# A change to a kernel

A Trainium2 kernel in raw Bass. Each change is traced through the code before it is run; then its result is given, and at the end why.

## The inputs

From the reference program:

~~~python
kernel_name = 'mk_lm_tower_d1_tok_ids1024_r4_df337a'
~~~

The reference program's inputs, by name, type and shape:

~~~text
x: int32 [8, 512]
L0_tok_weight: float32 [8000, 256]
L0_attn_w_aq: float32 [256, 8, 128]
L0_attn_w_ak: float32 [256, 8, 128]
L0_attn_w_av: float32 [256, 8, 128]
L0_attn_w_ao: float32 [8, 128, 256]
L0_ffn_Wr: float32 [256, 8]
L0_ffn_W1: float32 [8, 256, 1024]
L0_ffn_b1: float32 [8, 1024]
L0_ffn_W2: float32 [8, 1024, 256]
L0_ffn_b2: float32 [8, 256]
~~~

## The kernel

This version passes the check below. Parts that the changes do not touch are left out, as marked.

~~~python
import concourse.bass as bass
from concourse import mybir
from concourse.alu_op_type import AluOpType as ALU
from contextlib import ExitStack
F32 = mybir.dt.float32
F32R = mybir.dt.float32r
BF16 = mybir.dt.bfloat16
I32 = mybir.dt.int32
ACT = mybir.ActivationFunctionType
AX = mybir.AxisListType
P = 128
B, T, M = 8, 512, 256
H, D = 8, 128
VOCAB = 8000
N = B * T
TB = T // P
KT = M // P
NB = N // P
E, DI, TOPK = 8, 1024, 1024
EPS = 1e-5
ROWS = [(3, 0, 0, 0), (2, 1, 0, 512), (0, 1, 384, 896), (1, 0, 0, 1024)]
P_COL = {ib: col for ib, _, _, col in ROWS}
# ... lines 23 to 25 left out
T_FILLS = [([(2, 2), (2, 3), (3, 3)], 896), ([(0, 0), (0, 1), (0, 2), (0, 3)], 0),
           ([(1, 1), (1, 2), (1, 3)], 512)]
V_SLOT = {0: [0, 1], 1: [2], 2: [3], 3: [4], 4: [5], 5: [6], 6: [7], 7: []}
def build_attention(nc, a, ident, h2, x2, wr, shared):
    ctx = ExitStack()
    with ctx:
        def sb(name, shape, dt=F32):
            return ctx.enter_context(nc.sbuf_tensor(name, shape, dt))
# ... lines 34 to 39 left out
        neg_half = sb("neg_half", [P, TB])
# ... lines 41 to 50 left out
        xT = [sb(f"xT_{p}", [P, KT, T], F32R) for p in ("hi", "lo")]
# ... lines 52 to 74 left out
        def after(eng, name, count):
            if isinstance(count, int) and count <= 0:
                return
            eng.wait_ge(s[name], count)
# ... lines 79 to 92 left out
        def _(sp):
# ... lines 94 to 104 left out
            def store_h2(b):
                after(sp, "r_evac", b + 1)
                sp.dma_start(out_b[:, bass.ds(b * TB, TB), :], h2[:]).then_inc(s["h2_out"], 16)
# ... lines 108 to 124 left out
        def _(pool):
            nc.gpsimd.memset(neg_half[:], -0.5).then_inc(s["consts"], 1)
# ... lines 127 to 152 left out
            def norm(b, h, ks):
                alone(pool)
                for k in ks:
                    ib, _, _, col = ROWS[k]
                    pr = prob[:, h % 2, col:col + (ib + 1) * P]
                    nc.gpsimd.tensor_scalar(pr, pr, row_inv[:, h % 2, k:k + 1], 1.0,
                                            ALU.mult, ALU.mult).then_inc(s["norm_done"], 1)
            def add(b, h, x):
# ... lines 161 to 170 left out
                nc.gpsimd.tensor_tensor(cos[:], cos[:], sin[:], ALU.add).then_inc(s[f"{x}_add"], 1)
            def low(b, h, x):
                n = b * H + h
                cos, out = (q_cos, qT) if x == "q" else (k_cos, kT)
                after(pool, f"{x}_hi", n + 1)
                nc.gpsimd.tensor_tensor(out[1][:, h % 2, :], cos[:], out[0][:, h % 2, :].bitcast(F32),
                                        ALU.subtract).then_inc(s[f"{x}_lo"], 1)
# ... lines 178 to 206 left out
        def _(act):
            def hi_of(out, in_, name):
                nc.scalar.activation(out, in_, ACT.Copy).then_inc(s[name], 1)
# ... lines 210 to 216 left out
            def exp(b, h, k):
                n = b * H + h
                ib, bk, pc, col = ROWS[k]
# ... lines 220 to 222 left out
                nc.scalar.activation(pr, pr, ACT.Exp,
                                     bias=row_min[:, h % 2, k:k + 1], scale=-1.0,
                                     accum_out=row_sum[:, h % 2, k:k + 1]).then_inc(s["exp_done"], 1)
            def t_high(b, h, f):
                n = b * H + h
                pairs, col = T_FILLS[f]
# ... lines 229 to 294 left out
        def _(dve):
# ... lines 296 to 335 left out
            def t_low(b, h, f):
                n = b * H + h
                pairs, col = T_FILLS[f]
# ... lines 339 to 341 left out
            def minimum(b, h, k):
                n = b * H + h
                ib, bk, pc, col = ROWS[k]
                w = (ib + 1) * P
                nc.vector.tensor_tensor_reduce(prob[:, h % 2, col:col + w], s_ps[bk][:, pc:pc + w],
                                               mask_row[:, T - w:T], scale=-1.0 / D, scalar=3e38,
                                               op0=ALU.add, op1=ALU.min,
                                               accum_out=row_min[:, h % 2, k:k + 1])\
# ... lines 350 to 374 left out
            def normalise2(b, blocks):
# ... lines 376 to 378 left out
                for tb in blocks:
                    nc.vector.tensor_scalar(
                        x2[:, bass.ds(b * TB + tb, 1), :].rearrange("p o m -> p (o m)"),
                        h2[:, tb, :], mean_var2[:, tb, 0:1], rstd2[:, tb:tb + 1],
                        ALU.subtract, ALU.mult).then_inc(s["x2_ready"], 1)
# ... lines 384 to 460 left out
        def _(pe):
            PARTS = [(0, 0), (0, 1), (1, 0)]
# ... lines 463 to 490 left out
            def values(b, h, i):
# ... lines 492 to 494 left out
                products(proj_ps[i][:], [([t[:, kt, jb * P:(jb + 1) * P] for t in xT],
                                          [w[:, kt, g * 512:(g + 1) * 512] for w in w_qkv["v"]])
                                         for kt in range(KT)]).then_inc(s["v_proj"], 1)
            def scores(b, h, ks):
                n = b * H + h
                for k in ks:
                    ib, bk, pc, _ = ROWS[k]
# ... lines 502 to 506 left out
            def turn(b, h, f):
                n = b * H + h
                after(pe, "o_lo" if f == 1 else "t_lo", n if f == 1 else 3 * n + f // 2)
                for c, (jb, ib) in enumerate(T_FILLS[f][0]):
                    col = P_COL[ib] + jb * P
                    last = nc.tensor.transpose(t_ps[f][:, c * P:(c + 1) * P],
                                               prob[:, h % 2, col:col + P], ident[:])
# ... lines 514 to 591 left out
LIST_A = 32
CH = TOPK // P
HALF = 512
DT = DI // P
ROW = M + E
def build_middle(nc, a, ident, h2, x2, wr, score, score_rows, shared):
    ctx = ExitStack()
    with ctx:
        def sb(name, shape, dt=F32):
            return ctx.enter_context(nc.sbuf_tensor(name, shape, dt))
        def ps(name, shape=(P, 512)):
            return ctx.enter_context(nc.psum_tensor(name, list(shape), F32))
        NG = NB // TB
        EB = NB // 16
        top, total_e = sb("r_top", [P, NB]), sb("r_total", [P, NB])
        logit = sb("r_logit", [P, NB, E])
        stats, mean_var = sb("r_stats", [P, TB, 6]), sb("r_mean_var", [P, TB, 2])
        rstd, neg_half = sb("r_rstd", [P, TB]), sb("r_neg_half", [P, TB])
        groups_f, groups = sb("groups_f", [P, 2, P]), sb("groups", [P, 2, P], BF16)
        expert_i, expert_f = sb("expert_i", [P, E, P // E], I32), sb("expert_f", [P, P])
        own_i, own_f = sb("own_i", [P, 1], I32), sb("own_f", [P, 1])
        x2_flat = x2[:].rearrange("p b m -> p (b m)")
        taken = [0]
        def from_x2(size):
            taken[0] += size
            return x2_flat[:, taken[0] - size:taken[0]]
# ... lines 618 to 634 stand in the diff
        place_a, place_b = sb("place_a", [P, E, NB], I32), sb("place_b", [P, E, NB], I32)
        at_a, at_b = sb("at_a", [P, E, NB], BF16), sb("at_b", [P, E, NB], BF16)
        iota_i = sb("iota_i", [P, LIST_A], I32)
        iota32 = sb("iota32", [P, LIST_A], BF16)
        blk_i = sb("blk_i", [P, NB], I32)
        blk_no = sb("blk_no", [P, NB], BF16)
        tok_i = sb("tok_i", [P, 1], I32)
        tok_no = sb("tok_no", [P, 1])
        hot_a = sb("hot_a", [P, NB, LIST_A], BF16)
        hot_b = sb("hot_b", [P, NB, 3, LIST_A], BF16)
        list_tok = sb("list_tok", [LIST_A, LIST_A])
        list_f = sb("list_f", [LIST_A, LIST_A])
        tokens = [sb(f"tokens{e}", [P, CH], I32) for e in range(E)]
        raw1, raw2 = sb("raw1", [P, KT, DI]), sb("raw2", [P, DT, M])
        w1 = [[sb(f"w1_{i}{p}", [P, KT, DI], F32R) for p in ("hi", "lo")] for i in range(2)]
        w2 = [[sb(f"w2_{i}{p}", [P, DT, M], F32R) for p in ("hi", "lo")] for i in range(2)]
        b1_rows = sb("b1_rows", [E * DT, P])
        b1 = sb("b1", [P, E * DT])
        b1_e = [sb(f"b1_e{i}", [P, DT]) for i in range(2)]
        b2 = from_x2(E * M).rearrange("p (e m) -> p e m", m=M)
        got = [from_x2(CH * ROW).rearrange("p (c m) -> p c m", m=ROW) for i in range(2)]
        gate = [sb(f"gate{i}", [P, CH]) for i in range(2)]
        xT = [[sb(f"e_xT{i}{p}", [P, KT, TOPK], F32R) for p in ("hi", "lo")] for i in range(2)]
        hid = sb("hid", [P, 2, HALF])
        hT = [sb(f"hT_{p}", [P, 4, HALF], F32R) for p in ("hi", "lo")]
        y = [sb(f"y{i}", [P, TB, M]) for i in range(2)]
        up_ps = [ps("up0"), ps("up1")]
        y_ps = [[ps("y00"), ps("y01")], [ps("y10"), ps("y11")]]
        x_ps, l_ps = ps("x_ps"), ps("l_ps")
        r_xT = [y[i][:].rearrange("p (k t) m -> p k (t m)", k=KT) for i in range(2)]
        r_lT = [hid[0:E, i, :] for i in range(2)]
        r_x_ps = y_ps
# ... lines 667 to 673 stand in the diff
        block = ctx.enter_context(nc.Block())
        def after(eng, name, count):
            if isinstance(count, int) and count <= 0:
                return
            eng.wait_ge(s[name], count)
        def alone(eng):
            eng.sem_inc(s["e_apart"], 1)
        STEPS = 2 * DT
        RING = 4
        LAG = 2
# ... lines 684 to 691 stand in the diff
                after(sp, "w_lo2", 2 * e)
                sp.dma_start(raw1[:], a["w1"][e].rearrange("(t p) n -> p t n", p=P))\
                    .then_inc(s["raw_in"], 16)
                sp.dma_start(raw2[:], a["w2"][e].rearrange("(t p) m -> p t m", p=P))\
                    .then_inc(s["raw_in"], 16)
            sp.dma_start(groups_f[:], a["groups"][:, :, :]).then_inc(s["c_in"], 16)
            sp.dma_start(b1_rows[:], a["b1"].rearrange("e (t p) -> (e t) p", p=P))\
                .then_inc(s["c_in"], 16)
            load(0)
            sp.wait_ge(s["x2_ready"], NB)
            sp.dma_start(a["rows"].rearrange("(b p) m -> p b m", p=P)[:, NB - TB:NB, 0:M],
                         x2[:, NB - TB:NB, :]).then_inc(s["x2_out"], 16)
# ... lines 704 to 708 left out
            sp.dma_start(b2, a["b2"].rearrange("(o e) m -> o e m", o=1).to_broadcast([P, E, M]))\
                .then_inc(s["b2_in"], 16)
            experts(sp, lambda e, i, more, more2: load(e + 1) if more else None)
            for half in range(2):
                sp.wait_ge(s[f"added{half}"], 16 * TB * E)
        @block.gpsimd
        def _(pool):
            nc.gpsimd.memset(neg_half[:], -0.5).then_inc(s["r_const"], 1)
            nc.gpsimd.iota(expert_i[:], [[1, E], [0, P // E]], base=0, channel_multiplier=0)\
                .then_inc(s["c_const"], 1)
            nc.gpsimd.iota(tok_i[:], [[1, 1]], base=0, channel_multiplier=1)\
                .then_inc(s["c_const"], 1)
            pool.wait_ge(s["r_const"], 1)
            pool.wait_ge(s["r_aggr"], 1)
            nc.gpsimd.tensor_scalar(rstd[:], mean_var[:, :, 1], EPS, None, ALU.add)\
                .then_inc(s["r_eps"], 1)
            pool.wait_ge(s["r_eps"], 1)
            nc.gpsimd.tensor_tensor(rstd[:], rstd[:], neg_half[:], ALU.pow)\
                .then_inc(s["r_rstd"], 1)
            nc.gpsimd.iota(iota_i[:], [[1, LIST_A]], base=0, channel_multiplier=0)\
                .then_inc(s["c_const"], 1)
# ... lines 730 to 740 stand in the diff
                after(pool, "gate_ready", e - 1)
                alone(pool)
                for c in range(CH):
                    pool.indirect_dma_start(got[i][:, c, :], None, a["rows"][:, :],
                                            bass.IndirectOffsetOnAxis(tokens[e][:, c:c + 1], 0))\
                        .then_inc(s[f"rows_in{c // TB}{i}"], 16)
            def add(e, i, half):
# ... lines 748 to 751 left out
                for c in range(TB):
                    nc.gpsimd.tensor_scalar(y[half][:, c, :], y[half][:, c, :],
                                            gate[i][:, TB * half + c:TB * half + c + 1], 1.0,
                                            ALU.mult, ALU.mult).then_inc(s["y_gated"], 1)
# ... lines 756 to 758 left out
                for c in range(TB):
                    after(pool, "y_gated", TB * u + c + 1)
                    alone(pool)
                    pool.indirect_dma_start(a["out"][:, :],
                                            bass.IndirectOffsetOnAxis(
                                                tokens[e][:, TB * half + c:TB * half + c + 1], 0),
                                            y[half][:, c, :], None, compute_op=ALU.add)\
# ... lines 766 to 771 left out
            def body(e, i, more, more2):
                if e > 0:
                    add(e - 1, 1 - i, 1)
                if more2:
                    gather(e + 2, i)
                add(e, i, 0)
            experts(pool, body)
            add(E - 1, 1, 1)
        @block.vector
        def _(dve):
            step = [0]
            def chained(ins):
                step[0] += 1
                ins.then_inc(s["c_step"], 1)
                dve.wait_ge(s["c_step"], step[0])
# ... lines 787 to 792 left out
            def first_low(which, half):
                raw, w = ((raw1, w1), (raw2, w2))[which]
                n = (KT, DT)[which] // 2
                rows = slice(half * n, (half + 1) * n)
                dve.wait_ge(s["w_hi0"], 2 * which + half + 1)
                last = nc.vector.tensor_tensor(w[0][1][:, rows, :], raw[:, rows, :],
                                               w[0][0][:, rows, :].bitcast(F32), ALU.subtract)
                if half:
                    last.then_inc(s["w_lo2"], 1)
            for tb in range(TB):
                last = nc.vector.bn_stats(stats[:, tb, :], h2[:, tb, :])
            chained(last)
# ... lines 805 to 809 left out
            dve.wait_ge(s["r_rstd"], 1)
            for tb in range(TB):
                nc.vector.tensor_scalar(x2[:, NB - TB + tb, :], h2[:, tb, :], mean_var[:, tb, 0:1],
                                        rstd[:, tb:tb + 1], ALU.subtract, ALU.mult)\
                    .then_inc(s["x2_ready"], 1)
            for g in range(2, NG):
                copy_half(g)
                if g == 2:
                    dve.wait_ge(s["c_in"], 32)
                    dve.wait_ge(s["c_const"], 2)
                    nc.vector.tensor_scalar(own_i[:], tok_i[:], 4, None, ALU.logical_shift_right)
                    nc.vector.tensor_copy(tok_no[:], tok_i[:])
                    chained(nc.vector.tensor_copy(expert_f[:],
                                                  expert_i[:].rearrange("p e j -> p (e j)")))
                    chained(nc.vector.tensor_copy(own_f[:], own_i[:]))
                    chained(nc.vector.tensor_scalar(expert_f[:], expert_f[:], own_f[:, 0:1], None,
                                                    ALU.is_equal))
                    nc.vector.tensor_copy(groups[:, 0, :], expert_f[:])
                    nc.vector.tensor_tensor(groups[:, 1, :], expert_f[:], groups_f[:, 1, :], ALU.mult)\
                        .then_inc(s["c_groups"], 1)
                if g == 3:
# ... lines 831 to 837 stand in the diff
                    first_low((g - 4) // 2, g % 2)
            dve.wait_ge(s["r_logits_done"], NG)
            chained(nc.vector.tensor_reduce(top[:], r_l_ps, AX.X, ALU.max))
            nc.vector.tensor_tensor(logit[:], r_l_ps, top[:].unsqueeze(2).to_broadcast([P, NB, E]),
                                    ALU.subtract).then_inc(s["r_exp"], 1)
            dve.wait_ge(s["r_exp"], 2)
            chained(nc.vector.tensor_reduce(total_e[:], logit[:], AX.X, ALU.add))
            chained(nc.vector.reciprocal(total_e[:], total_e[:]))
            nc.vector.tensor_tensor(score[:].rearrange("p e b -> p b e"), logit[:],
                                    total_e[:].unsqueeze(2).to_broadcast([P, NB, E]), ALU.mult)\
                .then_inc(s["r_score"], 1)
            nc.vector.tensor_tensor(score_rows[:], logit[:],
                                    total_e[:].unsqueeze(2).to_broadcast([P, NB, E]), ALU.mult)\
# ... lines 851 to 861 stand in the diff
                                                       cand[:, k:k + 1].bitcast(F32), None,
# ... lines 863 to 925 stand in the diff
            def write_list(e, i):
                after(dve, "listed", e + 1)
                nc.vector.tensor_copy(list_tok[:], l_ps[0:LIST_A, 0:LIST_A]).then_inc(s["l_chain"], 1)
                dve.wait_ge(s["l_chain"], e * 3 + (chain0 + 2))
                nc.vector.scalar_tensor_tensor(list_f[:], l_ps[0:LIST_A, LIST_A:2 * LIST_A], float(P),
                                               list_tok[:], ALU.mult, ALU.add)\
                    .then_inc(s["l_chain"], 1)
                dve.wait_ge(s["l_chain"], e * 3 + (chain0 + 3))
                for q in range(P // LIST_A):
                    last = nc.vector.tensor_copy(
                        tokens[e][q * LIST_A:(q + 1) * LIST_A, :],
                        list_f[:].rearrange("a (c q) -> a q c", q=P // LIST_A)[:, q, :])
                last.then_inc(s["tok_ready"], 1)
            def low(out, in_, hi, name):
                nc.vector.tensor_tensor(out, in_, hi.bitcast(F32), ALU.subtract)\
                    .then_inc(s[name], 1)
            def split_weights(e, i, which):
                raw, w = ((raw1, w1), (raw2, w2))[which]
                after(dve, "w_hi2", 2 * (e - 1) + which + 1)
                low(w[i][1][:], raw[:], w[i][0][:], "w_lo2")
            def first_bias(e, i):
                after(dve, "b1_ready", e + 1)
                after(dve, "h_hi", STEPS * (e - 1))
                nc.vector.tensor_scalar(b1_e[i][:], b1[:, bass.ds(e * DT, DT)], 1.0, None, ALU.mult)\
                    .then_inc(s["b1_ready"], 1)
            def gates(e, i):
# ... lines 952 to 954 left out
                nc.vector.tensor_scalar(gate[i][:],
                                        got[i][:, :, bass.ds(e + M, 1)].rearrange("p c o -> p (c o)"),
                                        1.0, None, ALU.mult).then_inc(s["gate_ready"], 1)
            def xt_low(e, i, f):
# ... lines 959 to 965 stand in the diff
                dve.wait_ge(s["b2_in"], 16)
                after(dve, f"added{half}", 16 * TB * e)
                for k in range(2):
                    nc.vector.tensor_tensor(
                        y[half][:, 2 * k:2 * k + 2, :],
                        y_ps[half][k][:].rearrange("p (c m) -> p c m", m=M),
# ... lines 972 to 979 stand in the diff
                xt_low(0, 0, f)
            def body(e, i, more, more2):
                for t in range(STEPS):
# ... lines 983 to 992 left out
                    low(hT[1][:, t % RING, :], hid[:, t % 2, :],
                        hT[0][:, t % RING, :], "h_lo")
                    if t == LAG and not (isinstance(e, int) and e == 0):
                        results(e - 1, 1)
                    if t == DT + LAG:
                        results(e, 0)
# ... lines 999 to 1005 stand in the diff
                            first_bias(e + 1, 1 - i)
                        if t in (6, 8):
                            split_weights(e + 1, 1 - i, (t - 6) // 2)
            experts(dve, body)
            results(E - 1, 1)
        @block.scalar
        def _(act):
            def hi_of(out, in_, name):
                nc.scalar.activation(out, in_, ACT.Copy).then_inc(s[name], 1)
            def split_weights(e, i, which):
                raw, w = ((raw1, w1), (raw2, w2))[which]
                after(act, "raw_in", 32 * (e + 1))
                after(act, "down_done", STEPS * (e - 1))
                hi_of(w[i][0][:], raw[:], "w_hi2")
            def xt_high(e, i, f):
# ... lines 1021 to 1027 stand in the diff
                rows = slice(half * n, (half + 1) * n)
                act.wait_ge(s["raw_in"], 32)
                hi_of(w[0][0][:, rows, :], raw[:, rows, :], "w_hi0")
            for g in range(NG + 1):
                if g < NG:
# ... lines 1033 to 1035 left out
                    nc.scalar.activation(r_xT[g % 2][:, 0, :], r_x_ps[g % 2][0][:], ACT.Copy)\
                        .then_inc(s["r_copy0"], 1)
                if g >= 1:
# ... lines 1039 to 1042 left out
                    nc.scalar.activation(r_lT[u % 2], r_lT_ps[u % 2], ACT.Copy)\
                        .then_inc(s["r_lT"], 1)
                if 3 <= g < 7:
# ... lines 1046 to 1051 stand in the diff
                after(act, "b1_ready", e + 2)
                for t in range(STEPS):
                    k = e * STEPS + t
# ... lines 1055 to 1061 left out
                    nc.scalar.activation(hid[:, t % 2, :], up_ps[t % 2][:], ACT.Gelu, bias=bias)
                    after(act, "down_done", k - (RING - 1))
                    nc.scalar.activation(hT[0][:, t % RING, :], up_ps[t % 2][:], ACT.Gelu,
# ... lines 1065 to 1070 left out
        def _(pe):
            PARTS = [(0, 0), (0, 1), (1, 0)]
            def turn_score():
                for c in range(2):
                    last = nc.tensor.transpose(x_ps[:, c * P:(c + 1) * P],
                                               score[:].rearrange("p e (b c) -> p c (e b)", c=2)[:, c, :],
                                               ident[:])
                last.then_inc(s["turned"], 1)
            def total(which, n):
                return nc.tensor.matmul(l_ps[:, 0:n], groups[:, which, :], count_bf[:, 0:n],
                                        start=True, stop=True)
            pe.wait_ge(s["wr_in"], 16)
            for g in range(NG + 2):
                if g < NG:
                    pe.wait_ge(s["x2_ready"], TB * (g + 1))
                    for kt in range(KT):
                        if g >= 2:
                            pe.wait_ge(s[f"r_copy{kt}"], g - 1)
                        for tb in range(TB):
                            last = nc.tensor.transpose(r_x_ps[g % 2][kt][:, tb * P:(tb + 1) * P],
                                                       x2[:, TB * g + tb, kt * P:(kt + 1) * P],
                                                       ident[:])
                        last.then_inc(s["r_tr"], 1)
                if 1 <= g <= NG:
# ... lines 1095 to 1097 left out
                    for kt in range(KT):
                        pe.wait_ge(s[f"r_copy{kt}"], u + 1)
                        last = nc.tensor.matmul(r_lT_ps[u % 2], wr[:, kt, :], r_xT[u % 2][:, kt, :],
                                                start=kt == 0, stop=kt == KT - 1)
                    last.then_inc(s["r_logitsT"], 1)
                if g >= 2:
                    u = g - 2
                    pe.wait_ge(s["r_lT"], u + 1)
                    for tb in range(TB):
                        last = nc.tensor.transpose(r_l_ps[:, TB * u + tb, :],
                                                   r_lT[u % 2][:, tb * P:(tb + 1) * P],
                                                   ident[0:E, 0:E])
                    last.then_inc(s["r_logits_done"], 1)
                if g == 3:
                    pe.wait_ge(s["c_in"], 32)
                    nc.tensor.transpose(x_ps[:, 0:E * DT], b1_rows[:], ident[0:E * DT, 0:E * DT])\
                        .then_inc(s["b1_tr"], 1)
            pe.wait_ge(s["b1_ready"], 1)
            pe.wait_ge(s["r_score"], 1)
            turn_score()
            pe.wait_ge(s["c_groups"], 1)
            for r in range(ITERATIONS):
# ... lines 1120 to 1130 stand in the diff
            def write_list(e):
                after(pe, "hot_ready", e + 1)
                after(pe, "tok_ready", e)
                for t in range(NB):
                    last = nc.tensor.matmul(l_ps[0:LIST_A, 0:2 * LIST_A], hot_a[:, t, :],
                                            hot_b[:, t, 1:3, :].rearrange("p k b -> p (k b)"),
                                            start=t == 0, stop=t == NB - 1)
                last.then_inc(s["listed"], 1)
# ... lines 1139 to 1147 stand in the diff
                k = e * STEPS + t
                half, dt = divmod(t, DT)
                after(pe, "h_hi", k - 1)
                todo = [(w1[i][x][:, kt, dt * P:(dt + 1) * P],
# ... lines 1152 to 1157 stand in the diff
            def down(e, i, t):
                k = e * STEPS + t
                half, dt = divmod(t, DT)
# ... lines 1161 to 1163 left out
                for c in range(TB):
                    for n, (x, z) in enumerate(PARTS):
                        last = nc.tensor.matmul(
                            y_ps[half][c // 2][:, (c % 2) * M:(c % 2 + 1) * M],
                            hT[x][:, t % RING, c * P:(c + 1) * P], w2[i][z][:, dt, :],
# ... lines 1169 to 1182 stand in the diff
                    up(e, i, t)
                    if t >= LAG:
# ... lines 1185 to 1191 stand in the diff
                    if isinstance(e, int) and e == 0 and t in (2, 3):
                        turn(0, 0, t)
            experts(pe, body)
            for t in range(LAG):
                down(E - 1, 1, STEPS + t - LAG)
def build(nc, a):
    ctx = ExitStack()
    with ctx:
        def sb(name, shape):
            return ctx.enter_context(nc.sbuf_tensor(name, shape, F32))
        score, score_rows = sb("score", [P, E, NB]), sb("score_rows", [P, NB, E])
# ... lines 1203 to 1205 left out
        with (nc.sbuf_tensor("x2", [P, NB, M], F32) as x2, nc.sbuf_tensor("h2", [P, TB, M], F32) as h2,
              nc.sbuf_tensor("wr", [P, KT, E], F32) as wr):
            build_attention(nc, a, ident, h2, x2, wr, shared)
            build_middle(nc, a, ident, h2, x2, wr, score, score_rows, shared)
def kernel(x, L0_tok_weight, L0_attn_w_aq, L0_attn_w_ak, L0_attn_w_av, L0_attn_w_ao,
# ... lines 1211 to 1221 left out
    same = i[None, :] // NB == i[:, None] // NB
    arrays = {
# ... lines 1224 to 1227 left out
        "wr": L0_ffn_Wr, "w1": L0_ffn_W1, "b1": L0_ffn_b1, "w2": L0_ffn_W2, "b2": L0_ffn_b2,
        "rope": rope.astype(np.float32), "ident": np.eye(P, dtype=np.float32),
        "mask": np.where(later, np.float32(1e30), np.float32(0)),
        "groups": np.stack([same, same & later], 1).astype(np.float32),
# ... lines 1232 to 1241 left out
~~~

## The check

Each version is built for the chip and then run in the instruction-level simulator with its race detector on. The run must end, and the outputs must be finite and agree with the reference within bounds. A version can fail by a data race, a semaphore race, a deadlock, NaN or inf, wrong values, a read of memory that it has not written, or a refusal by the build. The simulator fills memory that was never written with NaN and refuses most reads of bytes that still belong to an earlier tile.

## Change 1, to the kernel above

~~~diff
--- before.py
+++ after.py
@@ -618,17 +618,22 @@
         scoreT = sb("scoreT", [P, 2 * P])
         least = sb("least", [P, 1], I32)
         ITERATIONS = 15
-        step_bits = sb("step_bits", [P, ITERATIONS, 3], I32)
+        FUSED = 11
         cand = sb("cand", [P, 3], I32)
+        back = sb("back", [P, ITERATIONS, 3], I32)
+        base3 = sb("base3", [P, 3], I32)
+        high = sb("high", [P, 1], I32)
+        low_cand = sb("low_cand", [P, 3], I32)
+        step_bits = sb("step_bits", [P, 2, 3], I32)
         hits = sb("hits", [P, 3, 2 * P], BF16)
         count_bf = sb("count_bf", [P, 3], BF16)
+        gelu_first = sb("gelu_first", [P, 1])
         enough = sb("enough", [P, 3])
         steps = sb("steps", [P, 1])
-        steps_i = sb("steps_i", [P, 1], I32)
         above, equal = from_x2(2 * P), from_x2(2 * P)
+        before_a, before_e = from_x2(2 * P), from_x2(2 * P)
         chosen = from_x2(2 * P)
-        need = sb("need", [P, 1])
-        base = sb("base", [P, 1])
+        need = sb("need", [P, 2])
         rank = sb("rank", [P, 2, P])
         all_ones = sb("all_ones", [P, 2 * P])
         place = sb("place", [P, E, NB], I32)
@@ -667,7 +672,7 @@
         r_lT_ps = [up_ps[i][0:E, :] for i in range(2)]
         r_l_ps = l_ps[:, 0:NB * E].rearrange("p (b e) -> p b e", e=E)
         names = """r_tr r_copy0 r_copy1 r_logitsT r_lT r_logits_done r_step r_exp r_score r_const r_aggr r_eps
-            r_rstd c_in b2_in c_const c_step c_groups s_step counted totalled marked ranked turned b1_tr b1_ready
+            r_rstd c_in b2_in c_const c_step c_groups s_step counted totalled marked ranked turned b1_tr b1_ready placed hot_b0
             w_hi0 raw_in w_hi2 w_lo2 up_done down_done h_hi h_lo e_xt_tr e_xt_hi e_xt_lo hot_ready listed
             tok_ready rows_in00 rows_in01 rows_in10 rows_in11 gate_ready y_b2 y_gated added0 added1 l_chain e_apart""".split()
         s = {n: ctx.enter_context(nc.semaphore(n)) for n in names} | shared
@@ -684,8 +689,11 @@
         def experts(eng, body):
             for e in range(E):
                 body(e, e % 2, e + 1 < E, e + 2 < E)
-        def wide(x):
-            return x.unsqueeze(2).to_broadcast([P, E, NB])
+        wide_iota = iota32[:].unsqueeze(1).to_broadcast([P, NB, LIST_A])
+        def spread(x, e):
+            return x[:, bass.ds(e, 1), :].rearrange("p o b -> p (o b)").unsqueeze(2)\
+                .to_broadcast([P, NB, LIST_A])
+        first_x_ps = [x_ps, up_ps[1]]
         @block.sync
         def _(sp):
             def load(e):
@@ -730,11 +738,15 @@
             nc.gpsimd.iota(blk_i[:], [[1, NB]], base=0, channel_multiplier=0)\
                 .then_inc(s["c_const"], 1)
             nc.gpsimd.memset(all_ones[:], 1.0).then_inc(s["c_const"], 1)
-            nc.gpsimd.memset(least[:], 0).then_inc(s["c_const"], 1)
-            for r in range(ITERATIONS):
-                for k in range(3):
-                    nc.gpsimd.memset(step_bits[:, r, k:k + 1], (k + 1) << (28 - 2 * r))\
+            for k in range(3):
+                nc.gpsimd.memset(cand[:, k:k + 1], (k + 1) << 28).then_inc(s["c_const"], 1)
+                for z in range(2):
+                    nc.gpsimd.memset(step_bits[:, z, k:k + 1], (k + 1) << (4 - 2 * z))\
                         .then_inc(s["c_const"], 1)
+                for r in range(ITERATIONS):
+                    nc.gpsimd.memset(back[:, r, k:k + 1],
+                                     -(k + 1) << (28 - 2 * r) if r in (FUSED, ITERATIONS - 1)
+                                     else -3 * (k + 1) << (26 - 2 * r)).then_inc(s["c_const"], 1)
             def gather(e, i):
                 after(pool, "tok_ready", e + 1)
                 after(pool, "e_xt_tr", 4 * (e - 1))
@@ -831,7 +843,7 @@
                     dve.wait_ge(s["b1_tr"], 1)
                     nc.vector.tensor_copy(b1[:], x_ps[:, 0:E * DT]).then_inc(s["b1_ready"], 1)
                 if g == 4:
-                    dve.wait_ge(s["c_const"], 6 + 3 * ITERATIONS)
+                    dve.wait_ge(s["c_const"], 5 + 3 * (3 + ITERATIONS))
                     nc.vector.tensor_copy(iota32[:], iota_i[:])
                     chained(nc.vector.tensor_copy(blk_no[:], blk_i[:]))
                 if g >= 4:
@@ -851,11 +863,14 @@
                 .then_inc(s["r_score"], 1)
             dve.wait_ge(s["turned"], 1)
             nc.vector.tensor_copy(scoreT[:], x_ps[:, 0:2 * P]).then_inc(s["s_step"], 1)
+            at = [1]
+            def search_step(ins):
+                at[0] += 1
+                ins.then_inc(s["s_step"], 1)
+            thrice = steps[:].to_broadcast([P, 3])
             for r in range(ITERATIONS):
-                dve.wait_ge(s["s_step"], 4 * r + 1)
-                nc.vector.tensor_tensor(cand[:], step_bits[:, r, :], least[:].to_broadcast([P, 3]),
-                                        ALU.bitwise_or).then_inc(s["s_step"], 1)
-                dve.wait_ge(s["s_step"], 4 * r + 2)
+                delta = float(1 << (28 - 2 * r))
+                dve.wait_ge(s["s_step"], at[0])
                 with nc.allow_low_precision(reason="counts up to 256 are exact in bfloat16"):
                     for k in range(3):
                         last = nc.vector.tensor_scalar(hits[:, k, :], scoreT[:],
@@ -863,63 +878,89 @@
                                                        ALU.is_ge, ALU.add,
                                                        accum_out=count_bf[:, k:k + 1])
                 last.then_inc(s["counted"], 1)
+                if r < FUSED:
+                    search_step(nc.vector.tensor_tensor(base3[:], cand[:], back[:, r, :], ALU.add))
+                elif r != FUSED + 1:
+                    before = cand if r == FUSED else low_cand
+                    search_step(nc.vector.tensor_tensor(base3[:], before[:], back[:, r, :], ALU.add))
                 dve.wait_ge(s["totalled"], r + 1)
-                nc.vector.tensor_scalar(enough[:], l_ps[:, 0:3], float(TOPK), None, ALU.is_ge, ALU.add,
-                                        accum_out=steps[:]).then_inc(s["s_step"], 1)
-                dve.wait_ge(s["s_step"], 4 * r + 3)
-                nc.vector.tensor_scalar(steps_i[:], steps[:], float(1 << (28 - 2 * r)), None, ALU.mult)\
-                    .then_inc(s["s_step"], 1)
-                dve.wait_ge(s["s_step"], 4 * r + 4)
-                nc.vector.tensor_tensor(least[:], least[:], steps_i[:], ALU.bitwise_or)\
-                    .then_inc(s["s_step"], 1)
-            dve.wait_ge(s["s_step"], 4 * ITERATIONS + 1)
+                search_step(nc.vector.tensor_scalar(enough[:], l_ps[:, 0:3], float(TOPK), None,
+                                                    ALU.is_ge, ALU.add, accum_out=steps[:]))
+                dve.wait_ge(s["s_step"], at[0])
+                if r < FUSED:
+                    search_step(nc.vector.scalar_tensor_tensor(cand[:], thrice, delta, base3[:],
+                                                               ALU.mult, ALU.add))
+                elif r == FUSED:
+                    search_step(nc.vector.scalar_tensor_tensor(high[:], steps[:], delta, base3[:, 0:1],
+                                                               ALU.mult, ALU.add))
+                    dve.wait_ge(s["s_step"], at[0])
+                    search_step(nc.vector.tensor_tensor(cand[:], step_bits[:, 0, :],
+                                                        high[:].to_broadcast([P, 3]), ALU.bitwise_or))
+                elif r < ITERATIONS - 1:
+                    rest = step_bits[:, 1, :] if r == FUSED + 1 else base3[:]
+                    search_step(nc.vector.scalar_tensor_tensor(low_cand[:], thrice, delta, rest,
+                                                               ALU.mult, ALU.add))
+                    dve.wait_ge(s["s_step"], at[0])
+                    search_step(nc.vector.tensor_tensor(cand[:], low_cand[:],
+                                                        high[:].to_broadcast([P, 3]), ALU.bitwise_or))
+                else:
+                    search_step(nc.vector.scalar_tensor_tensor(low_cand[:, 0:1], steps[:], delta,
+                                                               base3[:, 0:1], ALU.mult, ALU.add))
+                    dve.wait_ge(s["s_step"], at[0])
+                    search_step(nc.vector.tensor_tensor(least[:], low_cand[:, 0:1], high[:],
+                                                        ALU.bitwise_or))
+            dve.wait_ge(s["s_step"], at[0])
             dve.wait_ge(s["x2_out"], 16 * B)
-            def mark(out, op):
+            def mark(out, op, k):
                 with nc.allow_low_precision(reason="counts up to 256 are exact in bfloat16"):
                     return nc.vector.tensor_scalar(out, scoreT[:], least[:, 0:1].bitcast(F32), None,
-                                                   op, ALU.add, accum_out=count_bf[:, 0:1])
-            def ranks(marks, k):
-                dve.wait_ge(s["ranked"], k)
-                chained(nc.vector.tensor_copy(base[:], l_ps[:, 0:1]))
-                chained(nc.vector.tensor_tensor_scan(rank[:].rearrange("p c t -> p (c t)"), all_ones[:],
-                                                     marks, base[:, 0:1], ALU.mult, ALU.add))
-            flat_rank = rank[:].rearrange("p c t -> p (c t)")
-            mark(above, ALU.is_gt).then_inc(s["counted"], 1)
-            dve.wait_ge(s["totalled"], ITERATIONS + 1)
-            chained(nc.vector.tensor_scalar(need[:], l_ps[:, 0:1], -1.0, float(TOPK),
+                                                   op, ALU.add, accum_out=count_bf[:, k:k + 1])
+            def prefix(out, marks):
+                return nc.vector.tensor_tensor_scan(out, all_ones[:], marks, 0.0, ALU.mult, ALU.add)
+            mark(above, ALU.is_gt, 0)
+            mark(equal, ALU.is_equal, 1).then_inc(s["counted"], 1)
+            dve.wait_ge(s["counted"], ITERATIONS + 1)
+            prefix(before_a, above)
+            chained(prefix(before_e, equal))
+            nc.vector.scalar_tensor_tensor(before_a, above, -4.0 * TOPK, before_a, ALU.mult, ALU.add)
+            dve.wait_ge(s["ranked"], 1)
+            chained(nc.vector.tensor_scalar(need[:], l_ps[:, 4:6], -1.0, float(TOPK),
                                             ALU.mult, ALU.add))
-            mark(equal, ALU.is_equal).then_inc(s["marked"], 1)
-            ranks(equal, 1)
-            chained(nc.vector.scalar_tensor_tensor(chosen, flat_rank, need[:, 0:1], equal,
-                                                   ALU.is_le, ALU.mult))
-            chained(nc.vector.tensor_tensor(chosen, chosen, above, ALU.add))
-            with nc.allow_low_precision(reason="counts up to 256 are exact in bfloat16"):
-                nc.vector.tensor_reduce(count_bf[:, 0:1], chosen, AX.X, ALU.add)\
-                    .then_inc(s["marked"], 1)
-            ranks(chosen, 2)
-            nc.vector.scalar_tensor_tensor(flat_rank, chosen, -4.0 * TOPK, flat_rank,
-                                           ALU.mult, ALU.add).then_inc(s["marked"], 1)
+            nc.vector.scalar_tensor_tensor(chosen, before_e, need[:, 0:1], equal, ALU.is_le, ALU.mult)
+            chained(nc.vector.tensor_scalar(before_e, before_e, need[:, 0:1], need[:, 1:2],
+                                            ALU.min, ALU.subtract))
+            chained(nc.vector.scalar_tensor_tensor(before_a, chosen, -4.0 * TOPK, before_a,
+                                                   ALU.mult, ALU.add))
+            nc.vector.tensor_tensor(rank[:].rearrange("p c t -> p (c t)"), before_a, before_e, ALU.add)\
+                .then_inc(s["marked"], 1)
+            def places(e0, e1):
+                chained(nc.vector.tensor_scalar(
+                    place[:, e0:e1, :].rearrange("p e (b c) -> p c e b", c=2),
+                    x_ps[:, 0:E * NB].rearrange("p (c e b) -> p c e b", c=2, e=E)[:, :, e0:e1, :],
+                    5.0 * TOPK - 1.0, None, ALU.add))
+                nc.vector.tensor_scalar(place_a[:, e0:e1, :], place[:, e0:e1, :], 5, None,
+                                        ALU.logical_shift_right)
+                chained(nc.vector.tensor_scalar(place_b[:, e0:e1, :], place[:, e0:e1, :], LIST_A - 1,
+                                                None, ALU.bitwise_and))
+                nc.vector.tensor_copy(at_b[:, e0:e1, :], place_b[:, e0:e1, :])
+                nc.vector.tensor_copy(at_a[:, e0:e1, :], place_a[:, e0:e1, :])\
+                    .then_inc(s["placed"], 1)
             dve.wait_ge(s["turned"], 2)
-            chained(nc.vector.tensor_scalar(place[:].rearrange("p e (b c) -> p c e b", c=2),
-                                            x_ps[:, 0:E * NB].rearrange("p (c e b) -> p c e b", c=2, e=E),
-                                            4.0 * TOPK - 1.0, None, ALU.add))
-            chained(nc.vector.tensor_scalar(place_a[:], place[:], 5, None, ALU.logical_shift_right))
-            chained(nc.vector.tensor_scalar(place_b[:], place[:], LIST_A - 1, None, ALU.bitwise_and))
-            nc.vector.tensor_copy(at_a[:], place_a[:])
-            chained(nc.vector.tensor_copy(at_b[:], place_b[:]))
+            places(0, 1)
+            dve.wait_ge(s["placed"], 1)
             chain0 = 0
             def one_hots(e):
                 after(dve, "listed", e)
-                wide_iota = iota32[:].unsqueeze(1).to_broadcast([P, NB, LIST_A])
-                def spread(x):
-                    return x[:, bass.ds(e, 1), :].rearrange("p o b -> p (o b)").unsqueeze(2)\
-                        .to_broadcast([P, NB, LIST_A])
-                nc.vector.tensor_tensor(hot_a[:], spread(at_a), wide_iota, ALU.is_equal)
-                nc.vector.tensor_tensor(hot_b[:, :, 0, :], spread(at_b), wide_iota, ALU.is_equal)\
+                if e > 0:
+                    nc.vector.tensor_tensor(hot_a[:], spread(at_a, e), wide_iota, ALU.is_equal)
+                nc.vector.tensor_tensor(hot_b[:, :, 0, :], spread(at_b, e), wide_iota, ALU.is_equal)\
                     .then_inc(s["l_chain"], 1)
+                if e == 0:
+                    nc.vector.tensor_tensor(hot_a[:], spread(at_a, e), wide_iota, ALU.is_equal)
                 dve.wait_ge(s["l_chain"], e * 3 + (chain0 + 1))
-                nc.vector.tensor_scalar(hot_b[:, :, 1, :], hot_b[:, :, 0, :], tok_no[:, 0:1], None,
-                                        ALU.mult)
+                if e > 0:
+                    nc.vector.tensor_scalar(hot_b[:, :, 1, :], hot_b[:, :, 0, :], tok_no[:, 0:1], None,
+                                            ALU.mult)
                 nc.vector.tensor_tensor(hot_b[:, :, 2, :], hot_b[:, :, 0, :],
                                         blk_no[:].unsqueeze(2).to_broadcast([P, NB, LIST_A]),
                                         ALU.mult).then_inc(s["hot_ready"], 1)
@@ -959,7 +1000,8 @@
                 g, kt = divmod(f, 2)
                 after(dve, "e_xt_hi", 4 * e + f + 1)
                 cols = slice(g * HALF, (g + 1) * HALF)
-                low(xT[i][1][:, kt, cols], x_ps[:], xT[i][0][:, kt, cols], "e_xt_lo")
+                src = first_x_ps[kt] if e == 0 and g == 0 else x_ps
+                low(xT[i][1][:, kt, cols], src[:], xT[i][0][:, kt, cols], "e_xt_lo")
             def results(e, half):
                 u = 2 * e + half
                 after(dve, "down_done", DT * (u + 1))
@@ -972,8 +1014,10 @@
                         b2[:, bass.ds(e, 1), :].to_broadcast([P, 2, M]), ALU.add)\
                         .then_inc(s["y_b2"], 1)
             one_hots(0)
+            places(1, E)
             write_list(0, 0)
             first_bias(0, 0)
+            dve.wait_ge(s["placed"], 2)
             one_hots(1)
             write_list(1, 1)
             for f in range(2):
@@ -999,7 +1043,7 @@
                     if more2:
                         if t == 0:
                             one_hots(e + 2)
-                        if t == 5:
+                        if t == 7:
                             write_list(e + 2, i)
                     if more:
                         if t == 5:
@@ -1021,7 +1065,8 @@
                 g, kt = divmod(f, 2)
                 after(act, "e_xt_tr", 4 * e + f + 1)
                 after(act, "up_done", STEPS * (e - 1))
-                hi_of(xT[i][0][:, kt, g * HALF:(g + 1) * HALF], x_ps[:], "e_xt_hi")
+                src = first_x_ps[kt] if e == 0 and g == 0 else x_ps
+                hi_of(xT[i][0][:, kt, g * HALF:(g + 1) * HALF], src[:], "e_xt_hi")
             def first_high(which, half):
                 raw, w = ((raw1, w1), (raw2, w2))[which]
                 n = (KT, DT)[which] // 2
@@ -1046,6 +1091,11 @@
                     first_high((g - 3) // 2, (g - 3) % 2)
             act.wait_ge(s["r_exp"], 1)
             nc.scalar.activation(logit[:], logit[:], ACT.Exp).then_inc(s["r_exp"], 1)
+            act.wait_ge(s["r_const"], 1)
+            nc.scalar.activation(gelu_first[:], neg_half[:, 0:1], ACT.Gelu)
+            act.wait_ge(s["l_chain"], 1)
+            nc.scalar.activation(hot_b[:, :, 1, :], hot_b[:, :, 0, :], ACT.Copy, scale=tok_no[:, 0:1])\
+                .then_inc(s["hot_b0"], 1)
             for f in range(2):
                 xt_high(0, 0, f)
             def body(e, i, more, more2):
@@ -1120,11 +1170,12 @@
                 pe.wait_ge(s["counted"], r + 1)
                 total(0, 3).then_inc(s["totalled"], 1)
             pe.wait_ge(s["counted"], ITERATIONS + 1)
-            total(0, 1).then_inc(s["totalled"], 1)
-            for k in range(2):
-                pe.wait_ge(s["marked"], k + 1)
-                total(1, 1).then_inc(s["ranked"], 1)
-            pe.wait_ge(s["marked"], 3)
+            for k, terms in enumerate([((0, 0), (1, 1)), ((1, 0), (1, 1))]):
+                for n, (which, col) in enumerate(terms):
+                    last = nc.tensor.matmul(l_ps[:, 4 + k:5 + k], groups[:, which, :],
+                                            count_bf[:, col:col + 1], start=n == 0, stop=n == 1)
+            last.then_inc(s["ranked"], 1)
+            pe.wait_ge(s["marked"], 1)
             for c in range(2):
                 last = nc.tensor.transpose(x_ps[:, c * P:(c + 1) * P], rank[:, c, :], ident[:])
             last.then_inc(s["turned"], 1)
@@ -1139,9 +1190,12 @@
             def turn(e, i, f):
                 g, kt = divmod(f, 2)
                 after(pe, f"rows_in{g}{i}", 16 * TB * (e // 2 + 1))
-                after(pe, "e_xt_lo", 4 * e + f)
+                first = e == 0 and g == 0
+                if not first:
+                    after(pe, "e_xt_lo", 4 * e + f)
+                out = first_x_ps[kt] if first else x_ps
                 for c in range(TB):
-                    last = nc.tensor.transpose(x_ps[:, c * P:(c + 1) * P],
+                    last = nc.tensor.transpose(out[:, c * P:(c + 1) * P],
                                                got[i][:, TB * g + c, kt * P:(kt + 1) * P], ident[:])
                 last.then_inc(s["e_xt_tr"], 1)
             def up(e, i, t):
@@ -1152,6 +1206,8 @@
                          xT[i][z][:, kt, half * HALF:(half + 1) * HALF])
                         for kt in range(KT) for x, z in PARTS]
                 for c, (l, r) in enumerate(todo):
+                    if t == 0 and c == len(PARTS):
+                        after(pe, "e_xt_lo", 4 * e + 2)
                     last = nc.tensor.matmul(up_ps[t % 2][:], l, r, start=c == 0,
                                             stop=c == len(todo) - 1)
                 last.then_inc(s["up_done"], 1)
@@ -1169,14 +1225,22 @@
                             start=dt == 0 and c % 2 == 0 and n == 0,
                             stop=dt == DT - 1 and c % 2 == 1 and n == 2)
                 last.then_inc(s["down_done"], 1)
+            def keep_busy(n):
+                for _ in range(n):
+                    nc.tensor.matmul(up_ps[0][:], w1[0][0][:, 0, 0:P], w1[0][0][:, 0, 0:HALF],
+                                     start=True, stop=True)
+            pe.wait_ge(s["hot_b0"], 1)
             write_list(0)
+            pe.wait_ge(s["w_lo2"], 2)
+            keep_busy(10)
             write_list(1)
+            keep_busy(14)
             for f in range(2):
                 turn(0, 0, f)
             def body(e, i, more, more2):
                 for t in range(STEPS):
                     if t == 0:
-                        after(pe, "e_xt_lo", 4 * e + 2)
+                        after(pe, "e_xt_lo", 4 * e + 1)
                         after(pe, "w_lo2", 2 * e + 2)
                     if t == DT:
                         after(pe, "e_xt_lo", 4 * e + 4)
@@ -1185,7 +1249,7 @@
                         down(e, i, t - LAG)
                     elif not (isinstance(e, int) and e == 0):
                         down(e - 1, 1 - i, STEPS + t - LAG)
-                    if more2 and t == 2:
+                    if more2 and t == 5:
                         write_list(e + 2)
                     if more and 11 <= t < 15:
                         turn(e + 1, 1 - i, t - 11)
~~~

### Trace

1. Hunks in order.
- Buffers: `back`, `base3`, `high`, `low_cand`, `gelu_first` added, `step_bits` cut to [P,2,3], `before_a`/`before_e` taken from x2, `need` widened.
- Semaphores `placed` and `hot_b0` added.
- `spread`, `wide_iota`, `first_x_ps = [x_ps, up_ps[1]]`.
- Pool memsets for `cand`, `step_bits`, `back`; `c_const` target changed.
- Threshold search rewritten on `s_step`.
- Marking and ranking merged, using l_ps columns 4 and 5.
- `places` split into expert 0 and 1..7.
- ACT makes `hot_b[:, :, 1, :]` for e=0, plus an early Gelu.
- First turn uses up_ps[1]; an `e_xt_lo` wait moves inside `up`.
- `keep_busy` on up_ps[0]; list writing moves to t==5 (PE) and t==7 (DVE).

2. `c_const`. Increments: expert_i, tok_i, iota_i, blk_i, all_ones = 5; per k, 1 + 2 + 15 = 18, so 54. Total 59. The wait is 5 + 3*(3+15) = 59. It covers `cand`, `step_bits` and `back`. `least` loses its memset; its first access is now the write at r=14.

3. Search arithmetic. Is float32 exact on these int32 values? For r<11, `base3 = cand + back` gives least + (k+1)·2^(28-2r) − 3(k+1)·2^(26-2r) = least + (k+1)·2^(26-2r), and adding steps·delta gives the next candidate. r=0 starts at (k+1)<<28. At r=10 the granule is 2^6 and values stay below 2^30: 24 bits, exact. At r=11, `back` is −(k+1)·64, so `base3[:, 0:1]` is least and `high` = least + steps·64. `cand` becomes high | (k+1)<<4.
At r=12, `low_cand` = steps·16 + (k+1)·4, at most 60, under the 64 granule, so OR is exact. At r=13, back is −3(k+1)·1, giving low + (k+1), then + steps·4. At r=14, back is −(k+1), leaving low, plus steps. Every bit pair is settled. No shift is negative: r=14 takes the `28 - 2 * r` arm.

4. Search ordering. `base3` reads `cand`; `cand` is rewritten only after `dve.wait_ge(s["s_step"], at[0])`, which counts the base3 step. The hits' reads of `cand` end before `counted`, hence before `totalled`. At r=12 no base3 step is issued and `at` does not count one. l_ps is rewritten only after the next `counted`, which follows the read of `enough`. These waits are on one engine's own increments, and each demands all issued so far.

5. Rank algebra. l_ps column 4 is all above in the expert plus equal in earlier rows; column 5 is above plus equal in earlier rows. `need0` = 1024 − A − eq_before, `need1` = 1024 − above_before − eq_before. `min(before_e, need0) - need1` is min(eq_before + before_e, 1024 − A) + above_before − 1024. Adding prefix_a gives rank − 1024, minus 4096 when taken. `places` adds 5·1024 − 1: taken tokens get rank − 1 in 0..1023; others get at least 4095, so `place_a` is at least 127 and matches no iota. Negative `need0` in late rows clips rightly.

6. Rank ordering. `mark(equal...)` carries the increment and DVE waits for it before the scans. `before_a` is updated in place after `chained(prefix(before_e, equal))`. `chosen` reads `before_e`, then the next instruction rewrites it without a wait: a hazard? Both are on DVE; the Trainium skill states a strict FIFO there, and a read-after-write as the danger; this is a write after an earlier read, on which the skill is silent. `chosen` itself is read only after that chained wait. Two PE groups share the l_ps bank, but column 4's closes before column 5's `start` clears bits, so no partial sum is lost.

7. x2 space. above, equal, before_a, before_e, chosen = 1280; b2 2048; got 2·2112. Sum 7552 of 8192. got[1] now reaches past 7168 into blocks 28 and 29, stored by the last group's DMA. Could a gather overwrite them early? gather(1) needs `tok_ready` 2, which DVE posts after `dve.wait_ge(s["x2_out"], 16 * B)`, and after `r_logits_done` for PE's reads. b2 now ends at 3328, in block 12; the waits before its DMA (704 to 708) are left out, so that one edge cannot be checked. The new SBUF tensors net well under 200 bytes with about 7 KB apparently spare.

8. `places(1, E)` reads x_ps after `one_hots(0)`. The next x_ps writer is turn(0,0,0), behind `rows_in00`, behind the gather, behind `tok_ready` 1, posted by DVE later than the chained read. `placed` 1 and 2 are waited before one_hots(0) and one_hots(1); at_a's increment is issued after at_b.

9. e=0 one-hots. DVE writes hot_b plane 0, posts l_chain 1; ACT waits `l_chain` 1 and writes plane 1 from plane 0 and tok_no; DVE writes hot_a and plane 2, posts `hot_ready`. PE waits `hot_b0` 1 and `hot_ready` 1. one_hots(1) overwrites plane 1 after `listed` 1, which follows PE's wait on ACT. No cycle: ACT needs only l_chain 1. Copy with a pointer `scale`: the Trainium skill gives ACTIVATE per-partition scale pointers and says Copy has special operand handling, without forbidding this; tok_no up to 127 is exact in bf16. `neg_half` is ready by `r_const`.

10. up_ps[1] as turn target. turn(0,0,1) drops its wait; its earlier user, r_lT_ps[1], was drained through `r_lT`. Readers are ACT and DVE for f=1. up(0,0,1) rewrites it at t=1, but at t=0, c==3, PE waited `e_xt_lo` 2, after both reads. For c=0..2 only kt=0 is read, covered by `e_xt_lo` 1. turn(0,0,2) on x_ps still waits `e_xt_lo` 2. For e>0 the turn at f=3 already required 4e+3.

11. `keep_busy` reads w1[0][0] after `w_lo2` 2, so both halves are written; up_ps[0] has no outstanding reader after `r_lT`, and up(0,0,0) restarts the bank on PE in order.

12. Moved lists. One-hots at DVE t=0 post hot_ready e+3; PE at t=5 uses them; DVE at t=7 waits listed e+3. PE's t=5 list needs nothing DVE does after t=7's wait, since its earlier `down` needs only h_lo of t=3. Nothing needs the following gather(e+2) before step 10 of body e+1, so a later tok_ready leaves no ring.

13. Weighing: no fault is established. The riskiest accesses are up_ps[1] shared by the first turn and up, closed by `after(pe, "e_xt_lo", 4 * e + 2)` inside `up`, and got[1] over block 28, closed by the `x2_out` wait. Residual doubt lies with the hidden b2 wait and Copy's pointer scale. The forecast is a pass.

Verdict before the run: it passes the check (chance of passing: 80 in 100).

### Result

The version passed the check. It also gave the right result on a Trainium2 chip.

## Why change 1 passed

A near version read memory that it had not written, or went out of bounds:

~~~text
RuntimeError: Attempt to read data for sbuf tensor at_a (id: 84) accessed memory that's potentially conflicting with
  - wq_lo (line 33, 
~~~

From that version to this one (the hunks that bear on the fault; 11 others are left out):

~~~diff
--- before.py
+++ after.py
@@ -941,20 +944,22 @@
                                                 None, ALU.bitwise_and))
                 nc.vector.tensor_copy(at_b[:, e0:e1, :], place_b[:, e0:e1, :])
-                chained(nc.vector.tensor_copy(at_a[:, e0:e1, :], place_a[:, e0:e1, :]))
+                nc.vector.tensor_copy(at_a[:, e0:e1, :], place_a[:, e0:e1, :])\
+                    .then_inc(s["placed"], 1)
             dve.wait_ge(s["turned"], 2)
             places(0, 1)
+            dve.wait_ge(s["placed"], 1)
             chain0 = 0
             def one_hots(e):
                 after(dve, "listed", e)
-                wide_iota = iota32[:].unsqueeze(1).to_broadcast([P, NB, LIST_A])
-                def spread(x):
-                    return x[:, bass.ds(e, 1), :].rearrange("p o b -> p (o b)").unsqueeze(2)\
-                        .to_broadcast([P, NB, LIST_A])
-                nc.vector.tensor_tensor(hot_a[:], spread(at_a), wide_iota, ALU.is_equal)
-                nc.vector.tensor_tensor(hot_b[:, :, 0, :], spread(at_b), wide_iota, ALU.is_equal)\
+                if e > 0:
+                    nc.vector.tensor_tensor(hot_a[:], spread(at_a, e), wide_iota, ALU.is_equal)
+                nc.vector.tensor_tensor(hot_b[:, :, 0, :], spread(at_b, e), wide_iota, ALU.is_equal)\
                     .then_inc(s["l_chain"], 1)
+                if e == 0:
+                    nc.vector.tensor_tensor(hot_a[:], spread(at_a, e), wide_iota, ALU.is_equal)
                 dve.wait_ge(s["l_chain"], e * 3 + (chain0 + 1))
-                nc.vector.tensor_scalar(hot_b[:, :, 1, :], hot_b[:, :, 0, :], tok_no[:, 0:1], None,
-                                        ALU.mult)
+                if e > 0:
+                    nc.vector.tensor_scalar(hot_b[:, :, 1, :], hot_b[:, :, 0, :], tok_no[:, 0:1], None,
+                                            ALU.mult)
                 nc.vector.tensor_tensor(hot_b[:, :, 2, :], hot_b[:, :, 0, :],
                                         blk_no[:].unsqueeze(2).to_broadcast([P, NB, LIST_A]),
@@ -1009,6 +1015,8 @@
                         .then_inc(s["y_b2"], 1)
             one_hots(0)
+            places(1, E)
             write_list(0, 0)
             first_bias(0, 0)
+            dve.wait_ge(s["placed"], 2)
             one_hots(1)
             write_list(1, 1)
~~~

The search, ranks and lists hold as traced. The easiest break is the split of the one-hot sources. `places(0, 1)` fills only expert 0 of `at_a` and `at_b`, so experts 1 to 7 depend on the added call `places(1, E)` after `one_hots(0)`; `dve.wait_ge(s["placed"], 2)` stands before `one_hots(1)`. The increment sits on the later `at_a` copy, so the count covers `at_b` as well.

The near version has `places(0, 1)` but no second call. The lines common to both versions hold no other write of `at_a`, so expert 1's slice is never written there. `one_hots(1)` reads it through `spread(at_a)` in the `hot_a` instruction, before any read of `at_b`. That fits the message, which names `at_a` and reports bytes conflicting with `wq_lo`, an earlier tensor. The expert is likely 1; the message does not print it. The deciding rule, that most reads of bytes still belonging to an earlier tensor are refused, comes from the check and the message; the missing write comes from the code. The near version on a chip is not run.

The trace in hindsight. Step 8 carries the deciding point: it follows `places(1, E)` and the two `placed` waits to `one_hots(1)`. The recounts agree: 59 `c_const` increments, 7552 of 8192 floats in x2, and 24 bits at r=10.

Step 7 rests on left-out lines for the `b2` load. Its "about 7 KB apparently spare" fits the print: the tensors in the printed lines come to about 200.5 KiB a partition, against the roughly 208 KiB that the Trainium skill calls usable, with left-out lines 1203 to 1205 still to be added. Step 12 leans on waits in `down` and the DVE body that are left out. The right result in the simulator and on the chip settles the doubt over Copy with a pointer `scale`. No failure came from the `b2` edge in those runs, though its lines remain unseen.

To carry over. When one whole-tensor fill is split into slices so that the first consumer can start early, check that calls cover every slice and that each later slice's write is waited for before its first read.
